# A change to a kernel

A Trainium2 kernel in raw Bass. Each change is traced through the code before it is run; then its result is given, and at the end why.

## The inputs

The reference program's inputs, by name, type and shape:

~~~text
x: float32 [2, 512, 128]
ctx_1024: float32 [2, 154, 128]
mask_BxSxS2_bk0: bool [2, 512, 154]
L0_xattn_Wq: float32 [128, 128]
L0_xattn_bq: float32 [128]
L0_xattn_Wk: float32 [128, 128]
L0_xattn_bk: float32 [128]
L0_xattn_Wv: float32 [128, 128]
L0_xattn_bv: float32 [128]
L0_xattn_Wo: float32 [128, 128]
L0_xattn_bo: float32 [128]
L0_ffn_gate_w: float32 [8, 128]
L0_ffn_ln_w: float32 [128]
L0_ffn_ln_b: float32 [128]
L0_ffn_fc1s: float32 [8, 512, 128]
L0_ffn_b1s: float32 [8, 512]
L0_ffn_fc2s: float32 [8, 128, 512]
L0_ffn_b2s: float32 [8, 128]
L1_xattn_W_attn: float32 [128, 256]
L1_ffn_Wr: float32 [128, 32]
L1_ffn_br: float32 [32]
L1_ffn_Wg_s: float32 [128, 64]
L1_ffn_bg_s: float32 [64]
L1_ffn_Wu_s: float32 [128, 64]
L1_ffn_bu_s: float32 [64]
L1_ffn_Wd_s: float32 [64, 128]
L1_ffn_bd_s: float32 [128]
L1_ffn_Wg: float32 [32, 128, 64]
L1_ffn_bg: float32 [32, 64]
L1_ffn_Wu: float32 [32, 128, 64]
L1_ffn_bu: float32 [32, 64]
L1_ffn_Wd: float32 [32, 64, 128]
L1_ffn_bd: float32 [32, 128]
~~~

## The kernel

This version passes the check below. Parts that the changes do not touch are left out, as marked.

~~~python
from contextlib import ExitStack
import numpy as np
import concourse.bass as bass
from concourse import mybir
P = 128
D = 128
B, S = 2, 512
T = B * S // P
TB = T // B
SK = 154
HEADS, DH = 16, 8
HH = HEADS // 2
FLAT = HH * SK
NBLK = -(-FLAT // P)
HW = HH * DH
COMBOS = 2 * B
E0, F0 = 8, 512
FT = F0 // P
CAP = B * S // E0
E1, I1, TOP = 32, 64, 8
PAIRS = E1 // 2 + 1
RING = 5
STEPS = [(u, 0) for u in range(3)]
# ... lines 24 to 27 left out
NSTEP = len(STEPS)
LAST = {b: max(k for k in range(NSTEP) if STEPS[k][1] == b) for b in range(B)}
GW = 3 * P + P
REC = GW + 2
EPS = 1e-5
ROUGH_AT = (1, 3, 6, 7)
SECOND_PICKS = {0: (0, 2), 1: (2, 5), 2: (5, T)}
VGROUPS = ((0, 4), (4, 8), (8, NBLK))
SHIFTS = [28, 24, 20, 16, 12, 8, 4, 0]
EXACT = 5
MASKED = -3.0e38
NOSLOT = 200.0
# ... lines 40 to 44 left out
ALU = mybir.AluOpType
ACT = mybir.ActivationFunctionType
AX = mybir.AxisListType
PACK = {}
_at = 0
for _name, _width in (("ident", P), ("headmask", HH), ("vmask", NBLK * HH), ("tri", P), ("group", P),
                      ("iota", P), ("jf", len(SHIFTS)), ("jg", EXACT + 1), ("cand0", 1), ("bo", D), ("bq", 2), ("bk", 2), ("bv", 1),
                      ("ln_w", 1), ("ln_b", 1), ("bd_s", 1), ("b1", E0 * FT), ("esel", E0), ("row", 1)):
    PACK[_name] = (_at, _at + _width)
    _at += _width
NPACK = _at
def build(nc, x_d, ctx2_d, mask_d, watt_d, ind_d, pack_d, rows_d, gate_d, fc1_d, fc2_d, wout_d, wr_d, rec_d,
          bd_d, out_d):
    with ExitStack() as ctx:
        def sb(name, shape, dt=F32):
            return ctx.enter_context(nc.sbuf_tensor(name, shape, dt))
        def sem(name):
            return ctx.enter_context(nc.semaphore(name))
        def lay(base, names, parts=P):
            out, at = [], 0
            for shape in names:
                n = int(np.prod(shape[1:]))
                v = base[0:shape[0], at:at + n]
                ax = "abcd"[:len(shape) - 1]
                if len(shape) > 2:
                    v = v.rearrange(f"p ({' '.join(ax)}) -> p {' '.join(ax)}",
                                    **{a: m for a, m in zip(ax, shape[1:])})
                out.append(v)
                at += n
            assert at <= base.shape[1], (at, base.shape)
            return out
        bank = ctx.enter_context(nc.psum_tensor("bank", [P, 8, 512], F32))
        flat = bank[:, :, :].rearrange("p b c -> p (b c)")
        x = sb("x", [P, T, D])
        ctx2 = sb("ctx2", [P, B, 2 * SK])
        cwa = sb("cwa", [P, B, D])
        cwb = sb("cwb", [SK - P, B, D])
        mask = sb("mask", [P, T, SK], U8)
        keep = sb("keep", [P, T, SK], U8)
        watt = sb("watt", [P, 6, D])
        pack = sb("pack", [P, NPACK])
        rows = sb("rows", [1, E0 * D + E1])
        gate = sb("gate", [P, E0])
        fc2 = sb("fc2", [P, E0, FT, D])
        wout = sb("wout", [P, 2, D])
        wr = sb("wr", [P, E1])
        bd = sb("bd", [2 * E1, D])
        def const(name):
            return pack[:, PACK[name][0]:PACK[name][1]]
        ident = const("ident")
        br_row = rows[0:1, E0 * D:]
        b1 = const("b1").rearrange("p (e f) -> p e f", e=E0)
        arena_a = sb("arena_a", [P, E0 * T * P], F32R)
        qa, qb, ka, kb = lay(arena_a, ([P, 2, S], [P, 2, S], [P, 2, NBLK * P], [P, 2, NBLK * P]))
        pickT, = lay(arena_a, ([P, E0, T * P],))
        hhi, hlo = lay(arena_a, ([P, 2, 512], [P, 2, 512]))
        arena_b = sb("arena_b", [P, T * E0 * P], F32R)
        pick, = lay(arena_b, ([P, T, E0, P],))
        y3hi, y3lo, w3, whi, wlo, bdhi, bdlo = lay(arena_b, (
            [P, T * P], [P, T * P], [2 * E1, T * P], [P, RING, GW], [P, RING, 3 * P], [2 * E1, D], [E1, D]))
        arena_c = sb("arena_c", [P, 8192])
        vraw, vaug, pT = lay(arena_c, ([P, NBLK, D], [P, B, 2, NBLK, P], [P, 3, S]))
        ind = pT[HW:HW + HH, :, :].rearrange("p a b -> p (a b)")[:, 0:NBLK * P]
        ygT, hid, aff, left, wsel, wrow, slotT, sm = lay(arena_c, (
            [P, E0 * P], [P, 2, FT, P], [P, T, E1], [P, T, E1], [P, T, E1],
            [2 * E0, E0 * P], [E0, T * P // 2], [P, T, SK]))
        slotT = slotT.bitcast(BF16)
        screp, = lay(arena_c, ([P, T, E0, P // E0],))
        arena_d = sb("arena_d", [P, E0 * F0])
        fc1, = lay(arena_d, ([P, E0, F0],))
        sil, gu, hh, yT = lay(arena_d, ([P, 2, 512], [P, 2, 512], [P, 2, 512], [P, T * P]))
        pTa, pTb = lay(arena_d, ([P, B, TB * P], [SK - P, B, TB * P]))
        stats = sb("stats", [P, 2, TB, 6])
        mv = sb("mv", [P, 2, TB, 2])
        negmean = sb("negmean", [P, 2, TB])
        shift = sb("shift", [P, 2, TB])
        vareps = sb("vareps", [P, 2, TB])
        rstd = sb("rstd", [P, 2, TB])
        neghalf = sb("neghalf", [P, TB])
        warm = sb("warm", [P, 1])
        onesrow = sb("onesrow", [1, P])
        onesb = sb("onesb", [P, P], BF16)
        trib = sb("trib", [P, P], BF16)
        groupb = sb("groupb", [P, P], BF16)
        xn = sb("xn", [P, T, D])
        xnT = sb("xnT", [P, T * P])
        kT = sb("kT", [P, 2, B, SK])
        arena_e = sb("arena_e", [P, 2 * E0 * D], F32R)
        khi, klo = lay(arena_e, ([P, 2, B, SK], [P, 2, B, SK]))
        ohi, olo = lay(arena_e, ([P, E0, D], [P, E0, D]))
        smax = sb("smax", [P, COMBOS * TB, HH])
        osb = sb("osb", [P, S])
        att = sb("att", [P, S])
        attT = sb("attT", [P, S])
        x1 = sb("x1", [P, T, D])
        y0 = sb("y0", [P, T, D])
        res = sb("res", [P, T, D])
        x2, x3, out = x1, res, x
        gsum = sb("gsum", [P, E0])
        lg = sb("lg", [P, T, E0])
        sc = sb("sc", [P, T, E0])
        small = sb("small", [P, 4, T])
        srep = xnT
        junk = att[:, :].bitcast(BF16)
        count = sb("count", [P, 1])
        okb = sb("okb", [P, 1], BF16)
# ... lines 151 to 171 left out
        rec = sb("rec", [P, 3, REC])
        bias = sb("bias", [P, RING, 2])
        def f32(ap):
            return ap.bitcast(F32)
        L = {n: sem("ld_" + n) for n in ("x0", "x1", "ctx2", "watt", "pack", "rows", "gate", "fc1", "fc2", "mask", "wout", "wr", "bd", "ind")}
# ... lines 177 to 185 left out
        cw_psum cw_ready r1_psum r1_ready o1_psum x3_ready y3_ready y3T_psum y3T_ready y3hi_ready y3lo_ready
        lr_psum aff_ready wsel_ready wT_psum whi_ready w3_ready bdhi_ready bdlo_ready rec_ready0 rec_ready1 rec_ready2 split_ready
        bias_ready gate_psum up_psum upw_psum sil_ready gu_ready hh_ready hhi_ready hlo_ready down_done yT_ready
        warm_done outT_psum out_ready stored dve_chain""".split()
        Z = {n: sem(n) for n in names}
        block = ctx.enter_context(nc.Block())
        def indicators(copy, b, g):
            v = vaug[:, b, g, :, :].rearrange("p i (a h d) -> p i a h d", a=2, h=HH)
            mask_ = const("vmask").rearrange("p (i h) -> p i h", i=NBLK)
            copy(v[:, :, 1 - g], mask_[:, :, :, None].broadcast_to([P, NBLK, HH, DH])).then_inc(Z["ones_ready"], 1)
        @block.sync
        def _(sp):
# ... lines 198 to 206 left out
            sp.dma_start(wr[:, :], wr_d).then_inc(L["wr"], 16)
            sp.dma_start(bd[:, :], bd_d).then_inc(L["bd"], 16)
            for n in range(3):
                sp.dma_start(rec[:, n, :], rec_d[n]).then_inc(Z["rec_ready%d" % n], 16)
# ... lines 211 to 218 left out
        def _(pool):
            rstds = [0]
            def rsqrt(shifts=False):
                rstds[0] += 1
                pool.wait_ge(Z["var_ready"], rstds[0])
                h = (rstds[0] - 1) % 2
                pool.tensor_tensor(rstd[:, h], vareps[:, h], neghalf[:, :], ALU.pow).then_inc(Z["rstd_ready"], 1)
                if shifts:
                    pool.wait_ge(Z["rstd_ready"], rstds[0])
                    pool.tensor_tensor(shift[:, h], negmean[:, h], rstd[:, h], ALU.mult).then_inc(Z["shift_ready"], 1)
# ... lines 229 to 238 left out
            def expand(dst, src, c, rows):
                b, g = c // 2, c % 2
                expansions[0] += 1
                if expansions[0] > 1:
                    pool.wait_ge(Z["expanded"], expansions[0] - 1)
                pool.tensor_tensor(dst[0:rows, c % 2, 0:FLAT].rearrange("p (h k) -> p h k", h=HH),
                                   f32(src[0:rows, g, b, None, :]).broadcast_to([rows, HH, SK]),
                                   const("headmask")[0:rows, :, None].broadcast_to([rows, HH, SK]),
                                   ALU.mult).then_inc(Z["expanded"], 1)
            def values(b):
                pool.wait_ge(Z["vraw_ready"], 3 * (b + 1))
                for g in range(2):
                    v = vaug[:, b, g, :, :].rearrange("p i (a h d) -> p i a h d", a=2, h=HH)
                    pool.tensor_tensor(v[:, :, g], vraw[:, :, g * HW:(g + 1) * HW].rearrange("p i (h d) -> p i h d", h=HH),
                                       vm[:, :, :, None].broadcast_to([P, NBLK, HH, DH]), ALU.mult)\
                        .then_inc(Z["vaug_ready"], 1)
            vm = const("vmask").rearrange("p (i h) -> p i h", i=NBLK)
            pool.wait_ge(Z["klo_ready"], 1)
            expand(kb, klo, 0, HW)
            expand(ka, khi, 1, P)
            expand(kb, klo, 1, HW)
            pool.wait_ge(Z["expanded"], 3)
            values(0)
            rsqrt()
            for g in range(2):
                indicators(pool.tensor_copy, 1, g)
            for c in range(2, COMBOS):
                if c == 2:
                    pool.wait_ge(L["x0"], 16)
                    pool.wait_ge(L["x1"], 16)
                    pool.tensor_tensor(x1[:, :, :], x[:, :, :], const("bo")[:, None, :].broadcast_to([P, T, D]),
                                       ALU.add).then_inc(Z["xbo_ready"], 1)
                pool.wait_ge(Z["score_psum"], (c - 1) * NBLK)
                expand(ka, khi, c, P)
                expand(kb, klo, c, HW)
                if c == 2:
                    values(1)
            pool.wait_ge(L["mask"], 16)
            rsqrt()
            rsqrt()
            rsqrt()
            rsqrt(shifts=True)
            pool.wait_ge(Z["y0_ready"], 2 * TB)
            pool.tensor_tensor(res[:, :, :], x1[:, :, :], y0[:, :, :], ALU.add).then_inc(Z["res_ready"], 1)
            pool.memset(sm[:, :, :], MASKED).then_inc(Z["sm_filled"], 1)
            pool.wait_ge(Z["yhi_ready"], 1)
            pool.tensor_tensor(ylo[:, :, :], xn[:, :, :], f32(yhi[:, :, :]), ALU.subtract).then_inc(Z["ylo_ready"], 1)
            pool.wait_ge(Z["schi_ready"], 1)
            pool.tensor_tensor(schl[:, :, E0:], sc[:, :, :], f32(schl[:, :, 0:E0]), ALU.subtract)\
                .then_inc(Z["sclo_ready"], 1)
            pool.wait_ge(Z["gath_psum"], 2)
            pool.wait_ge(Z["wrow_psum"], 2)
            pool.wait_ge(Z["ylo_ready"], 1)
            pool.wait_ge(L["bd"], 16)
            pool.tensor_copy(bdhi[:, :], bd[:, :]).then_inc(Z["bdhi_ready"], 1)
            pool.wait_ge(Z["bdhi_ready"], 1)
            pool.tensor_tensor(bdlo[:, :], bd[0:E1, :], f32(bdhi[0:E1, :]), ALU.subtract).then_inc(Z["bdlo_ready"], 1)
            pool.wait_ge(Z["bdlo_ready"], 1)
            def split(n):
                r = n % RING
                pool.wait_ge(Z["rec_ready%d" % (n % 3)], 16 * (n // 3 + 1))
                if n >= RING:
                    pool.wait_ge(Z["down_done"], STEPS.index((n - RING, 1)) + 1)
                pool.tensor_copy(whi[:, r, :], rec[:, n % 3, 0:GW]).then_inc(Z["bias_ready"], 1)
                pool.tensor_copy(bias[:, r, :], rec[:, n % 3, GW:REC]).then_inc(Z["bias_ready"], 1)
                pool.wait_ge(Z["bias_ready"], 2 * (n + 1))
                pool.tensor_tensor(wlo[:, r, :], rec[:, n % 3, 0:3 * P], f32(whi[:, r, 0:3 * P]), ALU.subtract)\
                    .then_inc(Z["split_ready"], 1)
            for n in range(RING):
                split(n)
            for _ in ("x2", "x3"):
                rsqrt(shifts=True)
                rsqrt()
            for n in range(RING, PAIRS):
                split(n)
        @block.vector
        def _(dve):
            chain = [0]
            def link(ins):
                chain[0] += 1
                ins.then_inc(Z["dve_chain"], 1)
                dve.wait_ge(Z["dve_chain"], chain[0])
            norms = [0]
            def measure(src, t0):
                h = norms[0] % 2
                norms[0] += 1
                for i in range(TB):
                    ins = dve.bn_stats(stats[:, h, i, :], src[:, t0 + i, :])
                link(ins)
                return aggregate(norms[0])
            def aggregate(n):
                h = (n - 1) % 2
                for i in range(TB):
                    ins = dve.bn_aggr(mv[:, h, i, :], stats[:, h, i, :])
                link(ins)
                dve.tensor_scalar(negmean[:, h], mv[:, h, :, 0], -1.0, None, ALU.mult)
                dve.tensor_scalar_add(vareps[:, h], mv[:, h, :, 1], EPS).then_inc(Z["var_ready"], 1)
                return n
            def center(n, src, dst, t0, done):
                h = (n - 1) % 2
                dve.wait_ge(Z["rstd_ready"], n)
                for i in range(TB):
                    dve.tensor_scalar(dst[:, t0 + i, :], src[:, t0 + i, :], mv[:, h, i, 0:1], rstd[:, h, i:i + 1],
                                      ALU.subtract, ALU.mult).then_inc(Z[done], 1)
            def norm(src, dst, t0, done):
                center(measure(src, t0), src, dst, t0, done)
# ... lines 345 to 349 left out
            dve.wait_ge(Z["khi_ready"], 1)
            dve.tensor_tensor(klo[:, :, :, :], kT[:, :, :, :], f32(khi[:, :, :, :]), ALU.subtract)\
                .then_inc(Z["klo_ready"], 1)
            dve.tensor_tensor(ka[:, 0, 0:FLAT].rearrange("p (h k) -> p h k", h=HH),
# ... lines 354 to 356 left out
            def q_lo(c):
                dve.wait_ge(Z["qhi_ready"], 2 * c + 2)
                dve.scalar_tensor_tensor(qa[HW:P, c % 2, :], bank[HW:P, 6, :], const("bq")[HW:P, c % 2:c % 2 + 1],
                                         f32(qa[HW:P, c % 2, :]), ALU.add, ALU.subtract)\
                    .then_inc(Z["qlo_ready"], 1)
            def maxima(c, i):
                n = c * TB + i
                c0 = 3 * 512 * (i % 2) if c == 0 else 0
                dve.wait_ge(Z["rough_done"], n + 1)
                dve.tensor_reduce(smax[:, n, :], flat[:, c0:c0 + FLAT].rearrange("p (h k) -> p h k", h=HH), AX.X, ALU.max)\
                    .then_inc(Z["max_done"], 1)
            def normalise(c, c0=0, c1=S):
                g = c % 2
                own, other = slice(g * HW, (g + 1) * HW), slice((1 - g) * HW, (2 - g) * HW)
                dve.wait_ge(Z["osb_ready"], c + 1)
                if c >= 2:
                    dve.wait_ge(Z["attT_ready"], 1)
                link(dve.reciprocal(att[own, c0:c1], osb[other, c0:c1]))
                dve.tensor_tensor(att[own, c0:c1], osb[own, c0:c1], att[own, c0:c1], ALU.mult)\
                    .then_inc(Z["att_ready"], 1)
            def residual(b, c0=0, c1=S):
                dve.wait_ge(Z["proj_psum"], b + 1 + (c0 > 0))
                dve.wait_ge(Z["xbo_ready"], 1)
                v = x1[:, b * TB:(b + 1) * TB, :].rearrange("p t d -> p (t d)")[:, c0:c1]
                dve.tensor_tensor(v, bank[:, 4 if c0 else 7, c0:c1], v, ALU.add).then_inc(Z["x1_ready"], 1)
# ... lines 382 to 386 left out
            def logit_bank(b):
                return bank[:, (2, 6)[b], 0:TB * E0].rearrange("p (t e) -> p t e", t=TB)
            def gate_shift(b, n):
# ... lines 390 to 396 left out
                link(dve.tensor_reduce(small[:, 0, ts], lg[:, ts], AX.X, ALU.max))
                dve.tensor_tensor(lg[:, ts], lg[:, ts], small[:, 0, ts, None].broadcast_to([P, TB, E0]), ALU.subtract)\
                    .then_inc(Z["lgsub_ready"], 1)
            def gate_scores(b):
# ... lines 401 to 436 left out
            for a, rows in enumerate((slice(0, HW), slice(HW, P))):
                cs = slice(a * S // 2, (a + 1) * S // 2)
                dve.tensor_tensor(att[HW:P, cs], bank[HW:P, 5, cs], osb[rows, 0:S // 2], ALU.mult)\
                    .then_inc(Z["att_ready"], 1)
            norms[0] += 1
# ... lines 442 to 504 left out
            def picks(g, t):
                n = E0 // 2
                for e in range(g * n, (g + 1) * n):
                    ins = dve.tensor_scalar(pick[:, t, e, :], const("iota"), slot[:, t, e:e + 1], None, ALU.is_equal)
                ins.then_inc(Z["pick_ready"], 1)
            def picks_turned(e):
                for b in range(B):
                    if b and e >= 2:
                        low_out(e - 2)
                    dve.wait_ge(Z["slotb_psum"], 2 * e + b + 1)
                    dve.tensor_scalar(pickT[:, e, b * S:(b + 1) * S], bank[:, 5, :], const("row"), None, ALU.is_equal)\
                        .then_inc(Z["pickT_ready"], 1)
            def slot_scores(g):
                dve.wait_ge(Z["w_psum"], g + 1)
                n = E0 // 2
                dve.tensor_copy(wslot[:, g * n:(g + 1) * n], bank[:, 1, 0:n]).then_inc(Z["w_ready"], 1)
            def low_out(e):
                dve.wait_ge(Z["ohi_ready"], e + 1)
                dve.scalar_tensor_tensor(olo[:, e, :], bank[:, 4, 0:D], wslot[:, e:e + 1], f32(ohi[:, e, :]),
                                         ALU.mult, ALU.subtract).then_inc(Z["olo_ready"], 1)
            for t in range(T):
                picks(0, t)
# ... lines 527 to 575 left out
            def low_input(b):
                cs = slice(b * S, (b + 1) * S)
                dve.wait_ge(Z["y3hi_ready"], b + 1)
                dve.tensor_tensor(y3lo[:, cs], bank[:, 6 + b, :], f32(y3hi[:, cs]), ALU.subtract).then_inc(Z["y3lo_ready"], 1)
            def low_weights(b):
                cs = slice(b * S, (b + 1) * S)
                dve.wait_ge(Z["whi_ready"], b + 1)
                dve.tensor_tensor(w3[E1:2 * E1, cs], bank[0:E1, (4, 7)[b], :], f32(w3[0:E1, cs]), ALU.subtract)\
                    .then_inc(Z["w3_ready"], 1)
            def router(b):
                ts = slice(b * TB, (b + 1) * TB)
# ... lines 587 to 596 left out
                link(dve.reciprocal(wsum[:, 1, ts], wsum[:, 0, ts]))
                dve.tensor_tensor(wsel[:, ts], wsel[:, ts], wsum[:, 1, ts, None].broadcast_to([P, TB, E1]), ALU.mult)\
                    .then_inc(Z["wsel_ready"], 1)
            def gated(k):
                u, b = STEPS[k]
                dve.wait_ge(Z["sil_ready"], k + 1)
                dve.wait_ge(Z["up_psum"], k + 1)
                to = gu if u else hh
                dve.scalar_tensor_tensor(to[:, k % 2, :], bank[:, 2 + k % 2, :], bias[:, u % RING, 1:2], sil[:, k % 2, :],
                                         ALU.add, ALU.mult).then_inc(Z["gu_ready" if u else "hh_ready"], 1)
            def weighted(k):
                if STEPS[k][0]:
                    n = sum(u > 0 for u, _ in STEPS[:k + 1])
                    dve.wait_ge(Z["upw_psum"], n)
                    dve.wait_ge(Z["gu_ready"], n)
                    dve.tensor_tensor(hh[:, k % 2, :], gu[:, k % 2, :], bank[:, 5 - k % 2, :], ALU.mult)\
                        .then_inc(Z["hh_ready"], 1)
            def low_hidden(k):
                dve.wait_ge(Z["hhi_ready"], k + 1)
                dve.tensor_tensor(hlo[:, k % 2, :], hh[:, k % 2, :], f32(hhi[:, k % 2, :]), ALU.subtract)\
                    .then_inc(Z["hlo_ready"], 1)
            low_input(0)
# ... lines 619 to 641 left out
        def _(act):
# ... lines 643 to 652 left out
            def turned(b):
                act.wait_ge(Z["xnT_psum"], b + 1)
                act.copy(xnT[:, b * S:(b + 1) * S], bank[:, 6, :]).then_inc(Z["xnT_ready"], 1)
            def queries(c):
                act.wait_ge(Z["q_psum"], c + 1)
                bq = const("bq")[:, c % 2:c % 2 + 1]
                act.activation(qa[:, c % 2, :], bank[:, 6, :], ACT.Identity, bias=bq).then_inc(Z["qhi_ready"], 1)
                act.activation(qb[0:HW, c % 2, :], bank[0:HW, 6, :], ACT.Identity, bias=bq[0:HW])\
                    .then_inc(Z["qhi_ready"], 1)
            def values(b, r):
                if b and r == 0:
                    act.wait_ge(Z["vaug_ready"], 2 * b)
                i0, i1 = VGROUPS[r]
                act.wait_ge(Z["v_psum"], 3 * b + r + 1)
                act.copy(vraw[:, i0:i1, :].rearrange("p i d -> p (i d)"), bank[:, 6, 0:(i1 - i0) * P])\
                    .then_inc(Z["vraw_ready"], 1)
            def minus_max(c):
                act.wait_ge(Z["mT_psum"], c + 1)
                act.mul(qb[HW:HW + HH, c % 2, :], bank[0:HH, 7, :], -1.0).then_inc(Z["mT_ready"], 1)
            def with_bias(b, c0=0, c1=S):
                act.wait_ge(Z["att_ready"], 2 * (b + 1) + (c0 > 0))
                act.activation(attT[:, c0:c1], att[:, c0:c1], ACT.Identity, bias=const("bv"))\
                    .then_inc(Z["attT_ready"], 1)
            def outputs(c):
                act.wait_ge(Z["o_psum"], c + 1)
                if c:
                    act.wait_ge(Z["att_ready"], c)
                act.copy(osb[:, :], bank[:, 5, :]).then_inc(Z["osb_ready"], 1)
            def center(src, dst, t0, h, times, done):
                act.wait_ge(Z["shift_ready"], times)
                for i in range(TB):
                    act.activation(dst[:, t0 + i, :], src[:, t0 + i, :], ACT.Identity, bias=shift[:, h, i:i + 1],
                                   scale=rstd[:, h, i:i + 1]).then_inc(Z[done], 1)
            def gate_input(b):
                act.wait_ge(Z["x1T_psum"], b + 1)
                act.copy(xnT[:, b * S:(b + 1) * S], bank[:, b, :]).then_inc(Z["x1T_ready"], 1)
            def gate_exp(b):
                act.wait_ge(Z["lgsub_ready"], b + 1)
                v = lg[:, b * TB:(b + 1) * TB, :]
                act.activation(v, v, ACT.Exp).then_inc(Z["lgexp_ready"], 1)
            def gate_rows(b):
                act.wait_ge(Z["srep_psum"], b + 1)
                act.copy(srep[:, b * S:(b + 1) * S], bank[:, 3 + b, :]).then_inc(Z["srep_ready"], 1)
            turned(0)
            queries(0)
            act.wait_ge(L["ind"], 16)
            act.wait_ge(Z["pad_zero"], 2)
            for n in range(2):
                act.copy(kb[HW:HW + HH, n, :], ind).then_inc(Z["kb_ind"], 1)
            for g in range(2):
                indicators(act.copy, 0, g)
            for r in range(3):
                values(0, r)
# ... lines 706 to 738 left out
            for a, rows in enumerate((slice(0, HW), slice(HW, P))):
                act.copy(osb[rows, 0:S // 2], bank[0:HW, 5, a * S // 2:(a + 1) * S // 2]).then_inc(Z["osb_ready"], 1)
            gate_rows(0)
            for c0, c1 in ((0, S // 2), (S // 2, S)):
# ... lines 743 to 746 left out
            act.wait_ge(Z["cw_psum"], 1)
            act.copy(cwa[:, :, :].rearrange("p b d -> p (b d)"), bank[:, 0, 0:B * D])
            act.copy(cwb[:, :, :].rearrange("p b d -> p (b d)"), bank[0:SK - P, 0, B * D:2 * B * D])\
                .then_inc(Z["cw_ready"], 1)
            center(y0, xn, TB, 1, 1, "yh1_ready")
            act.wait_ge(Z["yh_ready"], TB)
            act.wait_ge(Z["yh1_ready"], TB)
            act.copy(yhi[:, :, :], xn[:, :, :]).then_inc(Z["yhi_ready"], 1)
            act.wait_ge(Z["sc_ready"], 2)
            act.copy(schl[:, :, 0:E0], sc[:, :, :]).then_inc(Z["schi_ready"], 1)
            act.copy(esel[:, :].rearrange("p (e j) -> p e j", e=E0), ident[0:E0, 0:E0, None].broadcast_to([E0, E0, P]))\
                .then_inc(Z["esel_ready"], 1)
            act.wait_ge(Z["warm_done"], 1)
            act.activation(warm[:, :], neghalf[:, 0:1], ACT.Gelu_apprx_tanh).then_inc(Z["warm_done"], 1)
            for b in range(B):
                act.wait_ge(Z["slotT_psum"], b + 1)
                act.copy(slotT[:, b * S:(b + 1) * S], bank[0:E0, 6 + b, :]).then_inc(Z["slotT_ready"], 1)
            def gathered(g):
                cs = slice(g * S, (g + 1) * S)
                act.wait_ge(Z["gath_psum"], g + 1)
                act.activation(ygT[:, cs], bank[:, 0, :], ACT.Identity, bias=const("ln_b"), scale=const("ln_w"))\
                    .then_inc(Z["ygT_ready"], 1)
            def gathered_scores(g):
                cs = slice(g * S, (g + 1) * S)
                act.wait_ge(Z["wrow_psum"], g + 1)
                act.copy(wrow[:, cs], bank[0:2 * E0, 1, :]).then_inc(Z["wrow_ready"], 1)
            def high_out(e):
                act.wait_ge(Z["fc2_psum"], e + 1)
                act.wait_ge(Z["w_ready"], 1 + 2 * e // E0)
                act.activation(ohi[:, e, :], bank[:, 4, 0:D], ACT.Copy, scale=wslot[:, e:e + 1])\
                    .then_inc(Z["ohi_ready"], 1)
# ... lines 778 to 781 left out
                act.wait_ge(Z["fc1_psum"], e + 1)
                for f in range(FT):
                    act.activation(hid[:, e % 2, f, :], bank[:, 2 + e % 2, f * P:(f + 1) * P], ACT.Gelu_apprx_tanh,
                                   bias=b1[:, e, f:f + 1]).then_inc(Z["hid_ready"], 1)
                if e == 0:
                    gathered_scores(0)
                if e == 3:
                    gathered(1)
                    gathered_scores(1)
            high_out(E0 - 2)
            high_out(E0 - 1)
            for b in range(B):
                act.wait_ge(Z["scat_psum"], b + 1)
                act.copy(xnT[:, b * S:(b + 1) * S], bank[:, 6 + b, :]).then_inc(Z["scT_ready"], 1)
            center(x2, xn, 0, 0, 2, "y2a_ready")
            for b in range(B):
                act.wait_ge(Z["y2T_psum"], b + 1)
                act.copy(xnT[:, b * S:(b + 1) * S], bank[:, 6 + b, :]).then_inc(Z["y2T_ready"], 1)
            def exponents(b, i0, i1):
                act.wait_ge(Z["negmax_ready"], b + 1)
                for t in range(b * TB + i0, b * TB + i1):
                    act.activation(sm[:, t, :], sm[:, t, :], ACT.Exp, bias=negmax[:, t:t + 1],
                                   accum_out=ssum[:, t:t + 1]).then_inc(Z["p1_ready"], 1)
            def turned_exponents(b):
                act.wait_ge(Z["p1T_psum"], b + 1)
                act.copy(pTa[:, b, :], bank[:, b, :]).then_inc(Z["p1T_ready"], 1)
                act.copy(pTb[:, b, :], bank[0:SK - P, 3 + 2 * b, :]).then_inc(Z["p1T_ready"], 1)
            exponents(0, 0, TB)
            exponents(1, 0, 1)
            turned_exponents(0)
            exponents(1, 1, TB)
            turned_exponents(1)
            act.wait_ge(Z["warm_done"], 2)
            act.activation(warm[:, :], neghalf[:, 0:1], ACT.Sigmoid).then_inc(Z["warm_done"], 1)
            center(x3, y0, 0, 0, 3, "y3a_ready")
            def router_input(b):
                act.wait_ge(Z["y3T_psum"], b + 1)
                act.copy(xnT[:, b * S:(b + 1) * S], bank[:, 6 + b, :]).then_inc(Z["y3T_ready"], 1)
                act.copy(y3hi[:, b * S:(b + 1) * S], bank[:, 6 + b, :]).then_inc(Z["y3hi_ready"], 1)
            def affinities(b):
                act.wait_ge(Z["lr_psum"], b + 1)
                act.activation(aff[:, b * TB:(b + 1) * TB, :].rearrange("p t e -> p (t e)"),
                               bank[:, (5, 7)[b], 0:TB * E1], ACT.Sigmoid).then_inc(Z["aff_ready"], 1)
            def high_weights(b):
                act.wait_ge(Z["wT_psum"], b + 1)
                act.copy(w3[0:E1, b * S:(b + 1) * S], bank[0:E1, (4, 7)[b], :]).then_inc(Z["whi_ready"], 1)
            def silu(k):
                if k >= 2:
                    act.wait_ge(Z["hh_ready"], k - 1)
                act.wait_ge(Z["gate_psum"], k + 1)
                act.activation(sil[:, k % 2, :], bank[:, k % 2, :], ACT.Silu, bias=bias[:, STEPS[k][0] % RING, 0:1])\
                    .then_inc(Z["sil_ready"], 1)
            def high_hidden(k):
                act.wait_ge(Z["hh_ready"], k + 1)
                if k >= 2:
                    act.wait_ge(Z["down_done"], k - 1)
                act.copy(hhi[:, k % 2, :], hh[:, k % 2, :]).then_inc(Z["hhi_ready"], 1)
            def result(b):
                act.wait_ge(Z["down_done"], LAST[b] + 1)
                act.activation(yT[:, b * S:(b + 1) * S], bank[:, 6 + b, :], ACT.Identity, bias=const("bd_s"))\
                    .then_inc(Z["yT_ready"], 1)
            router_input(0)
            affinities(0)
            silu(0)
            router_input(1)
            high_hidden(0)
            silu(1)
            high_weights(0)
            affinities(1)
            for k in range(2, NSTEP):
                silu(k)
                high_hidden(k - 1)
                if k == 4:
                    high_weights(1)
            result(0)
            high_hidden(NSTEP - 1)
            result(1)
        @block.tensor
        def _(pe):
            def turn(dst, src, n=P):
                return pe.transpose(dst, src, ident[0:n, 0:n])
            free6 = [None]
            def take6(sem_, count):
                if free6[0]:
                    pe.wait_ge(*free6[0])
                free6[0] = (sem_, count)
            pe.wait_ge(L["ctx2"], 16)
            pe.wait_ge(L["watt"], 16)
            for g in range(2):
                pe.matmul(bank[:, 3 + g, 0:B * SK], watt[:, 2 + g, :], ctx2[:, :, 0:SK], start=True, stop=True)\
                    .then_inc(Z["k_psum"], 1)
            pe.wait_ge(L["pack"], 16)
            def turned(b):
                take6(Z["xnT_ready"], b + 1)
                pe.wait_ge(Z["xn_ready"], TB * (b + 1))
                for i in range(TB):
                    ins = turn(bank[:, 6, i * P:(i + 1) * P], xn[:, b * TB + i, :])
                ins.then_inc(Z["xnT_psum"], 1)
            def queries(c):
                b, g = c // 2, c % 2
                take6(Z["qlo_ready"], c + 1)
                pe.wait_ge(Z["xnT_ready"], b + 1)
                pe.matmul(bank[:, 6, :], watt[:, g, :], xnT[:, b * S:(b + 1) * S], start=True, stop=True)\
                    .then_inc(Z["q_psum"], 1)
            def values(b, r):
                take6(Z["vraw_ready"], 3 * b + r + 1)
                i0, i1 = VGROUPS[r]
                for i in range(i0, i1):
                    o = (P * i) % SK
                    ins = pe.matmul(bank[:, 6, (i - i0) * D:(i - i0 + 1) * D], ctx2[:, b, o:o + P], watt[:, 4, :],
                                    start=True, stop=True)
                ins.then_inc(Z["v_psum"], 1)
# ... lines 894 to 924 left out
            def scores(c, i):
# ... lines 926 to 935 left out
                cols = slice(i * P, (i + 1) * P)
                pe.matmul(bank[:, 3 + n % 2, :], ka[:, c % 2, cols], qa[:, c % 2, :], start=True, stop=False)
                pe.matmul(bank[:, 3 + n % 2, :], kb[0:HW + HH, c % 2, cols], qb[0:HW + HH, c % 2, :],
                          start=False, stop=True).then_inc(Z["score_psum"], 1)
            def attend(c, i):
                b, g, n = c // 2, c % 2, c * NBLK + i
# ... lines 942 to 950 left out
            def project(b):
                pe.wait_ge(Z["mT_ready"], 3 + b)
                for i in range(TB):
                    half = b and i >= TB // 2
                    pe.wait_ge(Z["attT_ready"], b + 1 + half)
                    ins = pe.matmul(bank[:, 4 if half else 7, i * P:(i + 1) * P], attT[:, i * P:(i + 1) * P],
                                    watt[:, 5, :], start=True, stop=True)
                    if i == TB - 1 or (b and i == TB // 2 - 1):
                        ins.then_inc(Z["proj_psum"], 1)
            def gate_turn(b):
                for i in range(TB):
                    pe.wait_ge(Z["x1_ready"], 1 if b == 0 else 2 + 2 * i // TB)
                    ins = turn(bank[:, b, i * P:(i + 1) * P], x1[:, b * TB + i, :])
                ins.then_inc(Z["x1T_psum"], 1)
            def logits(b):
                pe.wait_ge(L["gate"], 16)
                pe.wait_ge(Z["x1T_ready"], b + 1)
                for i in range(TB):
                    t = b * TB + i
                    ins = pe.matmul(bank[:, (2, 6)[b], i * E0:(i + 1) * E0], xnT[:, t * P:(t + 1) * P], gate[:, :],
                                    start=True, stop=True)
                ins.then_inc(Z["logit_psum"], 1)
            def score_rows(b):
                pe.wait_ge(Z["screp_ready"], b + 1)
                for i in range(TB):
                    ins = turn(bank[:, 3 + b, i * P:(i + 1) * P], screp[:, b * TB + i].rearrange("p e j -> p (e j)"))
                ins.then_inc(Z["srep_psum"], 1)
# ... lines 978 to 1036 left out
            pe.matmul(bank[:, 6, 0:2 * T * E0], trib[:, :], gteq[:, :, :, :].rearrange("p k t e -> p (k t e)"),
                      start=True, stop=False)
            for t in range(T - 1):
                n = T - 1 - t
                for k in range(2):
                    pe.matmul(pv[:, k, t + 1:, :], onesb[:, :], gteq[:, k, t, None, :].broadcast_to([P, n, E0]),
                              start=False, stop=(t == T - 2 and k == 1))
            for t in range(T):
                ins = pe.matmul(bank[:, 7, 0:E0], onesb[:, :], gteq[:, 0, t, :], start=(t == 0), stop=(t == T - 1))
# ... lines 1046 to 1056 left out
            def gather(g, t0, t1):
                n = E0 // 2
                if g and t0 == 0 and t1:
                    pe.wait_ge(Z["ygT_ready"], g)
                for t in range(t0, t1):
                    pe.wait_ge(Z["pick_ready"], T * g + t + 1)
                    to = pick[:, t, g * n:(g + 1) * n, :].rearrange("p e s -> p (e s)")
                    pe.matmul(bank[:, 0, :], yhi[:, t, :], to, start=(t == 0), stop=False)
                    ins = pe.matmul(bank[:, 0, :], ylo[:, t, :], to, start=False, stop=(t == T - 1))
                    if t == T - 1:
                        ins.then_inc(Z["gath_psum"], 1)
            def gather_scores(g):
                n = E0 // 2
                if g:
                    pe.wait_ge(Z["w_ready"], g)
                for t in range(T):
                    ins = pe.matmul(bank[0:2 * E0, 1, :], schl[:, t, :],
                                    pick[:, t, g * n:(g + 1) * n, :].rearrange("p e s -> p (e s)"),
                                    start=(t == 0), stop=(t == T - 1))
                ins.then_inc(Z["wrow_psum"], 1)
            def slot_scores(g):
                n = E0 // 2
                pe.wait_ge(Z["wrow_ready"], g + 1)
                for j in range(n):
                    e = g * n + j
                    ins = pe.matmul(bank[:, 1, j:j + 1], wrow[:, e * P:(e + 1) * P],
                                    const("esel")[0:2 * E0, e:e + 1], start=True, stop=True)
                ins.then_inc(Z["w_psum"], 1)
            def slots_of(e, b):
                pe.wait_ge(Z["slotT_ready"], b + 1)
                pe.wait_ge(Z["esel_ready"], 1)
                if e or b:
                    pe.wait_ge(Z["pickT_ready"], 2 * e + b)
                pe.matmul(bank[:, 5, :], esel[:, e * P:(e + 1) * P], slotT[:, b * S:(b + 1) * S],
                          start=True, stop=True).then_inc(Z["slotb_psum"], 1)
            def first_layer(e):
                pe.wait_ge(Z["ygT_ready"], 1 + 2 * e // E0)
                if e >= 2:
                    pe.wait_ge(Z["hid_ready"], FT * (e - 1))
                for f in range(FT):
                    ins = pe.matmul(bank[:, 2 + e % 2, f * P:(f + 1) * P], fc1[:, e, f * P:(f + 1) * P],
                                    ygT[:, e * P:(e + 1) * P], start=True, stop=True)
                ins.then_inc(Z["fc1_psum"], 1)
            def second_layer(e):
                pe.wait_ge(Z["hid_ready"], FT * (e + 1))
                if e:
                    pe.wait_ge(Z["olo_ready"], e)
                pe.matmul(bank[:, 4, 0:D], onesrow[:, :], rows[0:1, e * D:(e + 1) * D], start=True, stop=False)
                for f in range(FT):
                    ins = pe.matmul(bank[:, 4, 0:D], hid[:, e % 2, f, :], fc2[:, e, f, :], start=False,
                                    stop=(f == FT - 1))
                ins.then_inc(Z["fc2_psum"], 1)
            def scatter(e):
                pe.wait_ge(Z["olo_ready"], e + 1)
                pe.wait_ge(Z["pickT_ready"], 2 * (e + 1))
                for b in range(B):
                    cs = slice(b * S, (b + 1) * S)
                    pe.matmul(bank[:, 6 + b, :], ohi[:, e, :], pickT[:, e, cs], start=(e == 0), stop=False)
                    ins = pe.matmul(bank[:, 6 + b, :], olo[:, e, :], pickT[:, e, cs], start=False, stop=(e == E0 - 1))
                    if e == E0 - 1:
                        ins.then_inc(Z["scat_psum"], 1)
# ... lines 1118 to 1141 left out
            def inputs_turned(b):
                for i in range(TB):
                    pe.wait_ge(Z["y2_ready" if b else "y2a_ready"], i + 1)
                    ins = turn(bank[:, 6 + b, i * P:(i + 1) * P], xn[:, b * TB + i, :])
                ins.then_inc(Z["y2T_psum"], 1)
            def cross_scores(b):
                pe.wait_ge(Z["y2T_ready"], b + 1)
                for i in range(TB):
                    d = bank[:, 2 + 2 * b, i * SK:(i + 1) * SK] if i < 3 else bank[:, 3 + 2 * b, 0:SK]
                    ins = pe.matmul(d, xnT[:, tile(b, i)], ctx2[:, b, 0:SK], start=True, stop=True)
                ins.then_inc(Z["s1_psum"], 1)
            def own_part(b):
                for i in range(TB):
                    ins = pe.matmul(bank[:, 6 + b, i * P:(i + 1) * P], xnT[:, tile(b, i)], wout[:, 1, :],
                                    start=True, stop=True)
                ins.then_inc(Z["r1_psum"], 1)
            def exponents_turned(b):
                for i in range(TB):
                    pe.wait_ge(Z["p1_ready"], TB * b + i + 1)
                    turn(bank[:, b, i * P:(i + 1) * P], sm[:, b * TB + i, 0:P])
                    ins = turn(bank[0:SK - P, 3 + 2 * b, i * P:(i + 1) * P], sm[:, b * TB + i, P:SK])
                ins.then_inc(Z["p1T_psum"], 1)
            def context_part(b):
                pe.wait_ge(Z["p1T_ready"], 2 * (b + 1))
                for i in range(TB):
                    d = bank[:, 2 + 2 * b, i * P:(i + 1) * P]
                    pe.matmul(d, pTa[:, b, i * P:(i + 1) * P], cwa[:, b, :], start=True, stop=False)
                    ins = pe.matmul(d, pTb[:, b, i * P:(i + 1) * P], cwb[:, b, :], start=False, stop=True)
                ins.then_inc(Z["o1_psum"], 1)
            def ffn_input_turned(b):
                for i in range(TB):
                    pe.wait_ge(Z["y3_ready" if b else "y3a_ready"], i + 1)
                    ins = turn(bank[:, 6 + b, i * P:(i + 1) * P], y0[:, b * TB + i, :])
                ins.then_inc(Z["y3T_psum"], 1)
            def router_logits(b):
                pe.wait_ge(Z["y3T_ready"], b + 1)
                if b:
                    pe.wait_ge(Z["y3lo_ready"], b + 1)
                d = bank[:, (5, 7)[b], 0:TB * E1]
                pe.matmul(d, onesrow[:, :], br_row[:, None, :].broadcast_to([1, TB, E1]), start=True, stop=False)
                for i in range(TB):
                    ins = pe.matmul(d[:, i * E1:(i + 1) * E1], xnT[:, tile(b, i)], wr[:, :], start=False, stop=(i == TB - 1))
                ins.then_inc(Z["lr_psum"], 1)
            def router_turned(b):
                pe.wait_ge(Z["wsel_ready"], b + 1)
                for i in range(TB):
                    ins = turn(bank[0:E1, (4, 7)[b], i * P:(i + 1) * P], wsel[:, b * TB + i, :])
                ins.then_inc(Z["wT_psum"], 1)
            def gate_and_up(k):
                u, b = STEPS[k]
                r = u % RING
                if b == 0:
                    pe.wait_ge(Z["split_ready"], u + 1)
                if k >= 2:
                    pe.wait_ge(Z["hh_ready"], k - 1)
                if u == 0:
                    pe.wait_ge(Z["y3hi_ready"], b + 1)
                cs = slice(b * S, (b + 1) * S)
                for j in range(2):
                    w = slice(j * P, (j + 1) * P)
                    d = bank[:, 2 * j + k % 2, :]
                    pe.matmul(d, whi[:, r, w], y3hi[:, cs], start=True, stop=False)
                    pe.matmul(d, wlo[:, r, w], y3hi[:, cs], start=False, stop=False)
                    if u == 0 and j == 0:
                        pe.wait_ge(Z["y3lo_ready"], b + 1)
                    ins = pe.matmul(d, whi[:, r, w], y3lo[:, cs], start=False, stop=True)
                    ins.then_inc(Z["up_psum" if j else "gate_psum"], 1)
            def router_weights(k):
                u, b = STEPS[k]
                if u:
                    if u == 1 or k == 1:
                        pe.wait_ge(Z["w3_ready"], b + 1)
                    pe.matmul(bank[:, 5 - k % 2, :], whi[0:2 * E1, u % RING, 3 * P:GW], w3[:, b * S:(b + 1) * S],
                              start=True, stop=True).then_inc(Z["upw_psum"], 1)
            def down_bias(b):
                cs = slice(b * S, (b + 1) * S)
                pe.wait_ge(Z["w3_ready"], b + 1)
                pe.wait_ge(Z["bdlo_ready"], 1)
                pe.matmul(bank[:, 6 + b, :], bdhi[:, :], w3[0:2 * E1, cs], start=(b == 1), stop=False,
                          skip_group_check=True)
                pe.matmul(bank[:, 6 + b, :], bdlo[:, :], w3[0:E1, cs], start=False, stop=False,
                          skip_group_check=True)
            def down(k):
                u, b = STEPS[k]
                r = u % RING
                pe.wait_ge(Z["hhi_ready"], k + 1)
                w = slice(2 * P, 3 * P)
                d = bank[:, 6 + b, :]
                pe.matmul(d, whi[:, r, w], hhi[:, k % 2, :], start=(k == 0), stop=False, skip_group_check=True)
                pe.matmul(d, wlo[:, r, w], hhi[:, k % 2, :], start=False, stop=False, skip_group_check=True)
                pe.wait_ge(Z["hlo_ready"], k + 1)
                pe.matmul(d, whi[:, r, w], hlo[:, k % 2, :], start=False, stop=(k == LAST[b]), skip_group_check=True)\
                    .then_inc(Z["down_done"], 1)
            def result_turned(b):
                pe.wait_ge(Z["yT_ready"], b + 1)
                for i in range(TB):
                    c = (b * TB + i) * P
                    ins = turn(bank[:, 6 + b, i * P:(i + 1) * P], yT[:, c:c + P])
                ins.then_inc(Z["outT_psum"], 1)
            inputs_turned(0)
            cross_scores(0)
            inputs_turned(1)
            cross_scores(1)
            own_part(0)
            own_part(1)
            exponents_turned(0)
            pe.wait_ge(Z["cw_ready"], 1)
            context_part(0)
            exponents_turned(1)
            context_part(1)
            ffn_input_turned(0)
            router_logits(0)
            gate_and_up(0)
            ffn_input_turned(1)
            gate_and_up(1)
            router_turned(0)
            down(0)
            router_logits(1)
            gate_and_up(2)
            router_weights(1)
            down_bias(0)
            router_weights(2)
            for k in range(3, NSTEP):
                if k == 5:
                    router_turned(1)
                gate_and_up(k)
                if k == 5:
# ... lines 1269 to 1275 left out
def constants():
    p = np.arange(P)
    c = {"ident": np.eye(P)}
    c["headmask"] = (p[:, None] % (HH * DH) // DH == np.arange(HH)).astype(np.float32)
    pair = P * np.arange(NBLK)[None, :, None] + p[:, None, None]
    c["vmask"] = (pair // SK == np.arange(HH)).astype(np.float32).reshape(P, NBLK * HH)
    c["tri"] = (p[:, None] < p[None, :]).astype(np.float32)
    c["group"] = (p[:, None] // 16 == p[None, :] // 16).astype(np.float32)
    c["esel"] = (p[:, None] % E0 == np.arange(E0)).astype(np.float32)
    c["row"] = p[:, None]
    c["iota"] = np.broadcast_to(p[None, :], (P, P))
    j = (p % 16).astype(np.float64)
    jf = np.zeros((P, len(SHIFTS)))
    for k in range(len(SHIFTS) - 1):
        jf[:, k] = j * 2.0 ** SHIFTS[k + 1] - 2.0 ** SHIFTS[k]
    c["jf"] = jf
    jg = np.zeros((P, EXACT + 1))
    for k in range(1, EXACT + 1):
        jg[:, k] = -j * 2.0 ** SHIFTS[k] + (jf[:, k] if k < EXACT else 0)
    c["jg"] = jg
    c["cand0"] = (np.minimum(p % 16, 4).astype(np.int64) << SHIFTS[0]).astype(np.int32).view(np.float32)[:, None]
    sel = np.zeros((PAIRS, P, P), np.float32)
    for q in range(1, PAIRS):
        for h in range(2):
            e = 2 * (q - 1) + h
            sel[q, e, h * I1:(h + 1) * I1] = 1
            sel[q, E1 + e, h * I1:(h + 1) * I1] = 1
    return {k: np.ascontiguousarray(v, dtype=np.float32) for k, v in c.items()}, sel
def kernel(**inputs):
    import concourse.bacc as bacc
    from concourse.bass_utils import run_bass_kernel_spmd as run
    i = {k: np.asarray(v) for k, v in inputs.items()}
    consts, sel = constants()
    col = lambda v: v.reshape(-1, 1)
    ctx = i["ctx_1024"]
    ctxT = ctx.transpose(2, 0, 1)
    twice = lambda v, g: np.concatenate([v[g * HW:(g + 1) * HW]] * 2)
    ind = (np.arange(NBLK * P)[None, :] // SK == np.arange(HH)[:, None]).astype(np.float32)
    vectors = {"bq": np.stack([twice(i["L0_xattn_bq"], g) for g in range(2)], axis=1),
               "bk": np.stack([twice(i["L0_xattn_bk"], g) for g in range(2)], axis=1),
               "bo": np.broadcast_to(i["L0_xattn_bo"], (P, D)), "bv": col(i["L0_xattn_bv"]),
               "ln_w": col(i["L0_ffn_ln_w"]), "ln_b": col(i["L0_ffn_ln_b"]), "bd_s": col(i["L1_ffn_bd_s"]),
               "b1": i["L0_ffn_b1s"].reshape(E0, FT, P).transpose(2, 0, 1).reshape(P, E0 * FT)}
    parts = {**consts, **vectors}
    rec = np.zeros((PAIRS, P, REC), np.float32)
    rec[:, :, 3 * P:GW] = sel
    rec[0, :, 0:I1] = i["L1_ffn_Wg_s"]
    rec[0, :, P:P + I1] = i["L1_ffn_Wu_s"]
    rec[0, 0:I1, 2 * P:3 * P] = i["L1_ffn_Wd_s"]
    rec[0, 0:I1, GW] = i["L1_ffn_bg_s"]
    rec[0, 0:I1, GW + 1] = i["L1_ffn_bu_s"]
    n = PAIRS - 1
    rec[1:, :, 0:P] = i["L1_ffn_Wg"].reshape(n, 2, D, I1).transpose(0, 2, 1, 3).reshape(n, D, P)
    rec[1:, :, P:2 * P] = i["L1_ffn_Wu"].reshape(n, 2, D, I1).transpose(0, 2, 1, 3).reshape(n, D, P)
    rec[1:, :, 2 * P:3 * P] = i["L1_ffn_Wd"].reshape(n, P, D)
    rec[1:, :, GW] = i["L1_ffn_bg"].reshape(n, P)
    rec[1:, :, GW + 1] = i["L1_ffn_bu"].reshape(n, P)
    arrays = {
        "x": i["x"].reshape(T, P, D).transpose(1, 0, 2),
        "ctx2": np.concatenate([ctxT, ctxT], axis=2),
        "mask": i["mask_BxSxS2_bk0"].reshape(T, P, SK).transpose(1, 0, 2),
        "watt": np.stack([twice(i["L0_xattn_W" + n], g).T for n in "qk" for g in range(2)]
                         + [i["L0_xattn_Wv"].T, i["L0_xattn_Wo"].T], axis=1),
        "ind": ind,
        "pack": np.concatenate([parts[n] for n in PACK], axis=1),
        "rows": np.concatenate([i["L0_ffn_b2s"].reshape(-1), i["L1_ffn_br"]])[None, :],
        "gate": i["L0_ffn_gate_w"].T,
        "fc1": i["L0_ffn_fc1s"].transpose(2, 0, 1),
        "fc2": i["L0_ffn_fc2s"].reshape(E0, D, FT, P).transpose(3, 0, 2, 1),
        "wout": i["L1_xattn_W_attn"].reshape(D, 2, D).transpose(2, 1, 0),
        "wr": i["L1_ffn_Wr"],
        "rec": rec,
        "bd": np.concatenate([i["L1_ffn_bd"]] * 2),
    }
    nc = bacc.Bacc("TRN2", target_bir_lowering=False, num_devices=1)
    arrays = {f"in_{k}": np.ascontiguousarray(v) for k, v in arrays.items()}
    args = [nc.dram_tensor(k, v.shape, mybir.dt.from_np(v.dtype), kind="ExternalInput").ap()
            for k, v in arrays.items()]
    out = nc.dram_tensor("out_0", (P, T, D), F32, kind="ExternalOutput").ap()
    build(nc, *args, out)
    r = run(nc, [arrays], core_ids=[0])
    return r.results[0]["out_0"].transpose(1, 0, 2).reshape(B, S, D)
~~~

## The check

Each version is built for the chip and then run in the instruction-level simulator with its race detector on. The run must end, and the outputs must be finite and agree with the reference within bounds. A version can fail by a data race, a semaphore race, a deadlock, NaN or inf, wrong values, a read of memory that it has not written, or a refusal by the build. The simulator fills memory that was never written with NaN and refuses most reads of bytes that still belong to an earlier tile.

## Change 1, to the kernel above

~~~diff
--- before.py
+++ after.py
@@ -88,7 +88,7 @@
         fc2 = sb("fc2", [P, E0, FT, D])
         wout = sb("wout", [P, 2, D])
         wr = sb("wr", [P, E1])
-        bd = sb("bd", [2 * E1, D])
+        bd = sb("bd", [3 * E1, D])
         def const(name):
             return pack[:, PACK[name][0]:PACK[name][1]]
         ident = const("ident")
@@ -100,8 +100,8 @@
         hhi, hlo = lay(arena_a, ([P, 2, 512], [P, 2, 512]))
         arena_b = sb("arena_b", [P, T * E0 * P], F32R)
         pick, = lay(arena_b, ([P, T, E0, P],))
-        y3hi, y3lo, w3, whi, wlo, bdhi, bdlo = lay(arena_b, (
-            [P, T * P], [P, T * P], [2 * E1, T * P], [P, RING, GW], [P, RING, 3 * P], [2 * E1, D], [E1, D]))
+        y3hi, y3lo, w3, whi, wlo, bd3 = lay(arena_b, (
+            [P, T * P], [P, T * P], [3 * E1, T * P], [P, RING, GW], [P, RING, 3 * P], [3 * E1, D]))
         arena_c = sb("arena_c", [P, 8192])
         vraw, vaug, pT = lay(arena_c, ([P, NBLK, D], [P, B, 2, NBLK, P], [P, 3, S]))
         ind = pT[HW:HW + HH, :, :].rearrange("p a b -> p (a b)")[:, 0:NBLK * P]
@@ -290,9 +290,10 @@
             pool.wait_ge(Z["wrow_psum"], 2)
             pool.wait_ge(Z["ylo_ready"], 1)
             pool.wait_ge(L["bd"], 16)
-            pool.tensor_copy(bdhi[:, :], bd[:, :]).then_inc(Z["bdhi_ready"], 1)
+            pool.tensor_copy(bd3[:, :], bd[:, :]).then_inc(Z["bdhi_ready"], 1)
             pool.wait_ge(Z["bdhi_ready"], 1)
-            pool.tensor_tensor(bdlo[:, :], bd[0:E1, :], f32(bdhi[0:E1, :]), ALU.subtract).then_inc(Z["bdlo_ready"], 1)
+            pool.tensor_tensor(bd3[2 * E1:3 * E1, :], bd[2 * E1:3 * E1, :], f32(bd3[2 * E1:3 * E1, :]), ALU.subtract)\
+                .then_inc(Z["bdlo_ready"], 1)
             pool.wait_ge(Z["bdlo_ready"], 1)
             def split(n):
                 r = n % RING
@@ -825,6 +826,7 @@
             def high_weights(b):
                 act.wait_ge(Z["wT_psum"], b + 1)
                 act.copy(w3[0:E1, b * S:(b + 1) * S], bank[0:E1, (4, 7)[b], :]).then_inc(Z["whi_ready"], 1)
+                act.copy(w3[2 * E1:3 * E1, b * S:(b + 1) * S], bank[0:E1, (4, 7)[b], :]).then_inc(Z["w3_ready"], 1)
             def silu(k):
                 if k >= 2:
                     act.wait_ge(Z["hh_ready"], k - 1)
@@ -1210,16 +1212,14 @@
                 u, b = STEPS[k]
                 if u:
                     if u == 1 or k == 1:
-                        pe.wait_ge(Z["w3_ready"], b + 1)
-                    pe.matmul(bank[:, 5 - k % 2, :], whi[0:2 * E1, u % RING, 3 * P:GW], w3[:, b * S:(b + 1) * S],
+                        pe.wait_ge(Z["w3_ready"], 2 * (b + 1))
+                    pe.matmul(bank[:, 5 - k % 2, :], whi[0:3 * E1, u % RING, 3 * P:GW], w3[:, b * S:(b + 1) * S],
                               start=True, stop=True).then_inc(Z["upw_psum"], 1)
             def down_bias(b):
                 cs = slice(b * S, (b + 1) * S)
-                pe.wait_ge(Z["w3_ready"], b + 1)
+                pe.wait_ge(Z["w3_ready"], 2 * (b + 1))
                 pe.wait_ge(Z["bdlo_ready"], 1)
-                pe.matmul(bank[:, 6 + b, :], bdhi[:, :], w3[0:2 * E1, cs], start=(b == 1), stop=False,
-                          skip_group_check=True)
-                pe.matmul(bank[:, 6 + b, :], bdlo[:, :], w3[0:E1, cs], start=False, stop=False,
+                pe.matmul(bank[:, 6 + b, :], bd3[:, :], w3[:, cs], start=(b == 1), stop=False,
                           skip_group_check=True)
             def down(k):
                 u, b = STEPS[k]
@@ -1345,7 +1345,7 @@
         "wout": i["L1_xattn_W_attn"].reshape(D, 2, D).transpose(2, 1, 0),
         "wr": i["L1_ffn_Wr"],
         "rec": rec,
-        "bd": np.concatenate([i["L1_ffn_bd"]] * 2),
+        "bd": np.concatenate([i["L1_ffn_bd"]] * 3),
     }
     nc = bacc.Bacc("TRN2", target_bir_lowering=False, num_devices=1)
     arrays = {f"in_{k}": np.ascontiguousarray(v) for k, v in arrays.items()}
~~~

### Trace

1. The diff, hunk by hunk.
- `bd` grows from 64 to 96 partitions of D columns.
- `bdhi` and `bdlo` become one `bd3` of [96, D]; `w3` becomes [96, 1024].
- Pool copies `bd` to `bd3`, then subtracts in place on rows 64:96. The semaphores are `bdhi_ready` and `bdlo_ready`.
- ACT `high_weights` gains a second copy from bank 4 (b=0) or 7 (b=1) to `w3[64:96]`, incrementing `w3_ready`.
- PE `router_weights` waits for `w3_ready` at 2*(b+1) and contracts over 96 rows.
- PE `down_bias` waits for the same count and uses one matmul in place of two.
- The host array `bd` is stacked three times.

2. Does the arena still fit? In columns: 1024 + 1024 + 1024 + 5·512 + 5·384 + 128 = 7680, and `arena_b` has T·E0·P = 8·8·128 = 8192. `bd3` starts at 7552, where `bdhi` started. The assert in `lay` holds. `bd` keeps D columns per partition, so SBUF use does not grow. The host gives 3·32 = 96 rows for `bd_d`, matching `bd[:, :]`.

3. Are the new bytes free of the earlier `pick`? `bd3` columns 7552:7680 lie in `pick` t=7 (7168:8192). Pool has passed `gath_psum` 2 and `wrow_psum` 2, the last readers of both groups, before it writes. Partitions 64:96 were inside those same accesses. `w3[64:96]`, columns 2048:3072, overlays `pick` t=2. ACT writes it after `wT_psum`, which PE raises in its queue long after the gathers it completes in program order. Those reads are therefore finished.

4. Is the in-place subtract legal and right? The copy writes all 96 rows, `pool.wait_ge(Z["bdhi_ready"], 1)` follows, then rows 64:96 become `bd - f32(bd3)`. Input and output have the same address pattern, so each element is read for its own result. All operands are in SBUF at partition 64 with 32 rows. PE waits for `bdlo_ready` 1 before its read, so rows 64:96 are the low part by then.

5. What does the fused bias compute? `bd3` rows are hi, hi, lo. `w3` rows are hi (ACT), lo (DVE), hi (ACT's new copy). The contraction is hi·hi + hi·lo + lo·hi, exactly the sum of the two old matmuls. For b=0 `start` is False and adds onto what `down(0)` opened in bank 6; for b=1 `start` is True in bank 7, as before. The values agree up to the order of fp32 additions.

6. Would `router_weights` now count the high part twice? `whi[0:96, ..., 3P:GW]` holds `sel`, built as zeros with ones only at rows e and E1+e, at most 63. Rows 64:96 are zeros, arriving through `rec` and Pool's full-height copy. They multiply finite `w3` rows, so they add 0. The count wait also guarantees that those rows have been written; no NaN is multiplied.

7. Can `w3_ready` be met by the wrong increments? For b=0 the increments are ACT's second copy and DVE `low_weights(0)`, in either order, total 2. A third needs `high_weights(1)`, which waits for `wT_psum` 2. PE issues `router_turned(1)` at k=5, after `router_weights(1)` at k=1 has passed count 2. So count 2 means exactly both. For b=1 count 4 is all increments. Neither ACT nor DVE waits on this semaphore in a printed line, so no cycle appears: ACT's copy 2 needs only what copy 1 needed.

8. Can PE overwrite a bank under the new ACT read? The next writer of bank 4 is `router_weights(1)`, since 5 − 1 = 4, and it waits for 2, covering the new copy and the DVE read. Bank 7 is next written by `down_bias(1)`, which waits for 4. The order is closed by the raised counts.

9. Who else reads banks 4 and 7 during the new copy? ACT issues copy 1 with `whi_ready`, then copy 2 with `w3_ready`. DVE `low_weights(b)` has `dve.wait_ge(Z["whi_ready"], b + 1)` and then reads `bank[0:E1, (4, 7)[b], :]`. Copy 1's completion releases DVE. At b=0, `whi_ready` becomes 1 and copy 2 is the very next ACT instruction, reading bank 4 partitions 0:32 over 512 columns. DVE reads bank 4 partitions 0:32 over the same 512 columns. Nothing orders the two.

10. Does read against read matter? The Trainium skill's PSUM page says that two different engines on one bank and quadrant at once raise PSUM_COLLISION, ScalarE read with VectorE read included, with wrong data for the readers. Before the change ACT's only read finished before `whi_ready` rose, so DVE was alone in the bank.

11. Could timing separate them? By the ScalarE page a 512-column ACTIVATE with immediates takes about 186 + 427 ns, with about 93 ns of back-to-back overlap. DVE wakes at the end of copy 1, while most of copy 2 remains, unless DVE is busy with earlier work. At b=1 the pair repeats on bank 7. Elsewhere the code holds DVE until both ACT reads of a bank end: `q_lo` waits for `2 * c + 2`, and `low_input` waits for `y3hi_ready`, set by the second copy. The SBUF side is clean: DVE reads `w3[0:32]` and writes `w3[32:64]` while ACT writes `w3[64:96]`.

12. Weighing. Shapes, arithmetic, counts, zero rows and reuse all close. One fault remains: the unordered ACT and DVE reads of bank 4, met first at b=0, then of bank 7. The forecast is a PSUM bank conflict, under the race class. The doubt is whether the detector treats two reads of a bank as a conflict; if it does not, the version would be expected to pass.

Verdict before the run: it fails with a data race (chance of passing: 42 in 100).

### Result

The version failed with a data race.

~~~text
PsumBankConflict: PSUM bank conflict (core 0): DVE READ(bank) and the earlier Activation READ(bank) both use PSUM bank 4, partitions 0-31, and nothing orders them: the earlier instruction is Activation instruction #176 and engine DVE is only synchronized with Activation instructions through #175.
Prior Instruction I-1488 : ACT TensorCopy out=[dt.float32r@arena_b_set+526336:[[8192, 32], [1, 512]]] in=[dt.float32@bank_set+2048:[[4096, 32], [1, 512]]]  update:S[w3_ready]++1
Current Instruction I-853 : DVE TensorTensor wait:S[whi_ready]>=1 out=[dt.float32r@arena_b_set+264192:[[8192, 32], [1, 512]]] in=[dt.float32@bank_set+2048:[[4096, 32], [1, 512]], dt.float32@arena_b_set+2048:[[8192, 32], [1, 512]]] op=AluOpType.subtract  update:S[w3_ready]++1
~~~

## Trying a fix

Step 9 found this fault. I-1488 is the new copy, ACT #176; I-853, `low_weights`, is synchronized through #175, the copy raising `whi_ready`. A repair must raise `whi_ready` after both bank reads. Exchanging the two semaphores covers banks 4 and 7 and preserves the counts.

~~~diff
--- before.py
+++ after.py
@@ -826,6 +826,6 @@
             def high_weights(b):
                 act.wait_ge(Z["wT_psum"], b + 1)
-                act.copy(w3[0:E1, b * S:(b + 1) * S], bank[0:E1, (4, 7)[b], :]).then_inc(Z["whi_ready"], 1)
-                act.copy(w3[2 * E1:3 * E1, b * S:(b + 1) * S], bank[0:E1, (4, 7)[b], :]).then_inc(Z["w3_ready"], 1)
+                act.copy(w3[0:E1, b * S:(b + 1) * S], bank[0:E1, (4, 7)[b], :]).then_inc(Z["w3_ready"], 1)
+                act.copy(w3[2 * E1:3 * E1, b * S:(b + 1) * S], bank[0:E1, (4, 7)[b], :]).then_inc(Z["whi_ready"], 1)
             def silu(k):
                 if k >= 2:
~~~

ACT finishes both reads before `whi_ready` releases DVE; the first copy is covered by ACT's order, as `cwa` is by `cw_ready`. Each b still gives `w3_ready` two increments, and the DVE one comes after both copies, so PE's counts 2 and 4 cover all 96 rows. No new wait or cycle appears. The remaining risk is a fault hidden behind this one, in the 96-row matmuls or in left-out lines; it looks small. Chance of passing: 90 in 100.

The patched version passed the check.

The run confirms that raising `whi_ready` from the second copy orders both ACT reads before DVE's; it was not run on a chip. This cures the fault and keeps the fused matmul, the second copy and the doubled counts. Moving `whi_ready` is not the only repair, though the text before the run says "must": with the semaphores of change 1 left as they were, a DVE wait for `w3_ready` at `2 * b + 1` would order the same two reads (not run). DVE gives up starting during the second copy, the very overlap that conflicted. The same line serves bank 7 at b=1, so no other printed place needs mending.

## Why change 1 failed

The deciding rule is from the Trainium skill's PSUM page: two engines may not use one bank and quadrant unordered, and a read against a read counts.

Before the change ACT's only read of the bank in `high_weights` was the one that raised `whi_ready`, so DVE's wait covered it.

A chip would be at risk too (not run): the PSUM page measured ScalarE-read with VectorE-read as raising `PSUM_COLLISION` and mostly giving wrong data when they overlap.

The trace in hindsight. The forecast was right. Step 9 decided it, and step 10 supplied the rule. Step 8 leans on left-out lines for where `down_bias(1)` is called; the printed `start=(b == 1)` only suggests that it is bank 7's first writer of that group. The first result settles the doubt in step 12: the detector does treat two unordered reads of a bank as a conflict. The patched version keeps the fused matmul, the zero `sel` rows and the doubled counts, which supports steps 5 to 8 in the simulator.

To carry over. When a PSUM access is added after the instruction whose semaphore releases another engine onto the same bank and quadrant, check that something orders the new access against the other engine's too, even if both only read.
